# A change to a kernel

A Trainium2 kernel in raw Bass for eight cores. Each change is traced through the code before it is run; then its result is given, and at the end why.

## The inputs

From the reference program:

~~~python
kernel_name = 'mk_decoder_preln_d4_seqx_r8_9e159d'
~~~

The reference program's inputs, by name, type and shape, before any split over the cores:

~~~text
x: float32 [8, 256, 128]
ctx_1024: float32 [8, 64, 128]
mask_1xSxS2_if1: int32 [1, 256, 64]
L0_attn_Wq: float32 [128, 128]
L0_attn_Wk: float32 [128, 128]
L0_attn_Wv: float32 [128, 128]
L0_attn_Wo: float32 [128, 128]
L0_attn_norm_w: float32 [16]
L0_xattn_Wq: float32 [128, 128]
L0_xattn_bq: float32 [128]
L0_xattn_Wk: float32 [128, 128]
L0_xattn_bk: float32 [128]
L0_xattn_Wv: float32 [128, 128]
L0_xattn_bv: float32 [128]
L0_xattn_Wo: float32 [128, 128]
L0_xattn_bo: float32 [128]
L0_ffn_weight: float32 [128, 128]
L0_ffn_bias: float32 [128]
L1_attn_W_kv: float32 [128, 32]
L1_attn_g_kv: float32 [32]
L1_attn_W_kdec: float32 [32, 128]
L1_attn_W_vdec: float32 [32, 128]
L1_attn_W_q: float32 [128, 64]
L1_attn_W_qdec: float32 [64, 128]
L1_attn_W_krope: float32 [128, 512]
L1_attn_W_qrope: float32 [64, 512]
L1_attn_W_o: float32 [128, 128]
L1_ffn_centroids: float32 [16, 128]
L1_ffn_expert_biases: float32 [16]
L1_ffn_Wr: float32 [16, 128, 128]
L1_ffn_br: float32 [16, 128]
L1_ffn_Ws: float32 [2, 128, 128]
L1_ffn_bs: float32 [2, 128]
L2_attn_q_proj_weight: float32 [128, 128]
L2_attn_k_proj_weight: float32 [128, 128]
L2_attn_v_proj_weight: float32 [128, 128]
L2_attn_o_proj_weight: float32 [128, 128]
L2_xattn_Wq: float32 [128, 128]
L2_xattn_bq: float32 [128]
L2_xattn_Wk: float32 [128, 128]
L2_xattn_bk: float32 [128]
L2_xattn_Wv: float32 [128, 128]
L2_xattn_bv: float32 [128]
L2_xattn_Wo: float32 [128, 128]
L2_xattn_bo: float32 [128]
L2_ffn_router_w: float32 [64, 128]
L2_ffn_e_bias: float32 [64]
L2_ffn_gate_w: float32 [64, 128, 64]
L2_ffn_up_w: float32 [64, 128, 64]
L2_ffn_down_w: float32 [64, 64, 128]
L2_ffn_sh_gate_w: float32 [128, 256]
L2_ffn_sh_up_w: float32 [128, 256]
L2_ffn_sh_down_w: float32 [256, 128]
L3_attn_wq: float32 [128, 128]
L3_attn_wk: float32 [128, 128]
L3_attn_wv: float32 [128, 128]
L3_attn_wo: float32 [128, 128]
L3_attn_norm1_w: float32 [128]
L3_attn_norm2_w: float32 [128]
L3_attn_w1: float32 [512, 128]
L3_attn_w2: float32 [128, 512]
L3_attn_w3: float32 [512, 128]
L3_xattn_Wq: float32 [128, 128]
L3_xattn_bq: float32 [128]
L3_xattn_Aq: float32 [16, 128]
L3_xattn_Bq: float32 [128, 16]
L3_xattn_Wf: float32 [256, 128]
L3_xattn_bf: float32 [256]
L3_xattn_Af: float32 [16, 128]
L3_xattn_Bf: float32 [256, 16]
L3_xattn_Wp: float32 [128, 128]
L3_xattn_bp: float32 [128]
L3_xattn_Ap: float32 [16, 128]
L3_xattn_Bp: float32 [128, 16]
L3_ffn_Wr: float32 [8, 128]
L3_ffn_W1: float32 [8, 512, 128]
L3_ffn_b1: float32 [8, 512]
L3_ffn_W2: float32 [8, 128, 512]
L3_ffn_b2: float32 [8, 128]
~~~

## The kernel

This version passes the check below. Parts that the changes do not touch are left out, as marked.

~~~python
from contextlib import ExitStack, contextmanager
import numpy as np
import concourse.bass as bass
from concourse import mybir
F32 = mybir.dt.float32
F32R = mybir.dt.float32r
BF16 = mybir.dt.bfloat16
I32 = mybir.dt.int32
ALU = mybir.AluOpType
ACT = mybir.ActivationFunctionType
X = mybir.AxisListType.X
ds = bass.ds
P = 128
ALL = 8
B = 1
S = 256
T = S // P
ALL_TILES = ALL * T
C = 64
NEG = -1.0e30
LN_EPS = 1e-5
class Steps:
    def __init__(self, eng, sem, turn, per_turn):
        self.eng, self.sem, self.turn, self.per_turn, self.n = eng, sem, turn, per_turn, 0
    def done(self, instruction):
        instruction.then_inc(self.sem, 1)
        self.n += 1
    def settle(self):
        self.eng.wait_ge(self.sem, self.turn * self.per_turn + self.n)
    def close(self):
        assert self.n == self.per_turn, (self.n, self.per_turn)
@contextmanager
def layer(nc, net, name):
    with ExitStack() as own:
# ... lines 35 to 39 left out
        def sb(what, shape, dtype=F32):
            return own.enter_context(nc.sbuf_tensor(f"{name}_{what}", shape, dtype))
# ... lines 42 to 46 left out
        if held:
            held.close()
        net.retired = (sems, kept)
ROOT_STEPS = 8
SEED, TUNED = 0x5F1FFFF9, (0.703952253, 2.38924456)
def inverse_root(own, v, y, a):
    dve = own.eng
    own.done(dve.tensor_scalar(y.bitcast(I32), v.bitcast(I32), 1, None, ALU.logical_shift_right))
    own.settle()
    own.done(dve.tensor_scalar(y.bitcast(I32), y.bitcast(I32), -1, SEED, ALU.mult, ALU.add))
    own.settle()
    for factor, constant in ((TUNED[0], TUNED[0] * TUNED[1]), (0.5, 1.5)):
        own.done(dve.tensor_tensor(a, y, y, ALU.mult))
        own.settle()
        own.done(dve.scalar_tensor_tensor(a, a, -factor, v, ALU.mult, ALU.mult))
        own.settle()
        own.done(dve.scalar_tensor_tensor(y, a, constant, y, ALU.add, ALU.mult))
        own.settle()
def norm_steps(tiles):
    return tiles + 1 + ROOT_STEPS
NORM_STEPS = norm_steps(T)
def norm_scales(dve, net, sem, some=slice(0, T), before=0):
    tiles = some.stop - some.start
    own = Steps(dve, sem, 1, before)
    for n in range(some.start, some.stop):
        own.done(dve.bn_aggr(net.moments[:, n, :], net.stats[:, n, :]))
    own.settle()
    v = net.norm_a[:, some]
    own.done(dve.tensor_scalar(v, net.var[:, some], 1.0, LN_EPS, ALU.mult, ALU.add))
# ... lines 76 to 81 stand in the diff
        dve.tensor_scalar(h[:, t, :].unsqueeze(1), net.x[:, ds(n, 1), :], net.mean[:, ds(n, 1)], net.rstd[:, ds(n, 1)],
                          ALU.subtract, ALU.mult).then_inc(ready, 1)
def residual(own, net, b, y, tiles=T):
    dve = own.eng
    rows = net.x[:, ds(b * tiles, tiles), :]
    own.done(dve.tensor_tensor(rows, rows, y, ALU.add))
    own.settle()
    for t in range(tiles):
        own.done(dve.bn_stats(net.stats[:, ds(b * tiles + t, 1), :], net.x[:, ds(b * tiles + t, 1), :]))
RESIDUAL_STEPS = 1 + T
def keep_warm(pe, net, times, bank=7):
    for _ in range(times):
        pe.matmul(net.psum[:, bank, :], net.zeros_bf[:, 0:P], net.zeros_bf[:], start=True, stop=True)
def make_constants(pool, net, made):
    consts = net.weights["consts"]
    pool.wait_ge(net.loaded["consts"], 16)
    pool.tensor_copy(net.ident_bf, net.ident).then_inc(made, 1)
    for wide, field, times in ((net.late_keys, "late_keys", 4), (net.early_queries, "early_queries", 4),
                               (net.late_context, "late_context", 8), (net.early_rows, "early_rows", 2)):
        n = consts[field].shape[1]
        pool.tensor_copy(wide[:].rearrange("p (g s) -> p g s", s=n),
                         consts[field].unsqueeze(1).to_broadcast([P, times, n])).then_inc(made, 1)
# ... lines 104 to 110 stand in the diff
def in_turns(eng, steps):
    first = -max(lead for lead, _, _ in steps)
    last = max(turns - lead for lead, _, turns in steps)
    for turn in range(first, last):
        for lead, step, turns in steps:
            if 0 <= turn + lead < turns:
                step(turn + lead)
def linear_attention_and_cross(nc, net):
    H, D, G = 8, 16, 2
    J = H // G
    DUO, FIRST = 2, 4
    E1 = D + 1
    w, wx, w8 = net.weights["L0_attn"], net.weights["L0_xattn"], net.weights["L0_ffn"]["W"]
    CROSS, TT, PREPARE = ALL // DUO, DUO * T, ALL
# ... lines 125 to 128 left out
    with layer(nc, net, "l0a") as (sem, sb):
# ... lines 130 to 137 left out
        ROWS = DUO * T * H
        raw, sq = sb("raw", [P, 2, ROWS, E1]), sb("sq", [P, 2, ROWS, E1])
        var, den, rms, tmp = (sb(n, [P, ROWS]) for n in ("var", "den", "rms", "tmp"))
# ... lines 141 to 147 left out
        keep, penalty = sb("keep", [P, T, C]), sb("penalty", [P, T, C])
# ... lines 149 to 160 left out
        moments, cleared, made, norm_step, centred = sem("moments"), sem("cleared"), sem("made"), sem("norm_step"), sem("centred")
# ... lines 162 to 167 left out
        rms_steps, tail_steps = 3 + ROOT_STEPS, 1 + DUO * T
# ... lines 169 to 186 left out
        with nc.Block(no_gpsimd_drain=True) as block:
            @block.gpsimd
            def _(pool):
# ... lines 190 to 195 left out
                make_constants(pool, net, made)
                for b in range(ALL):
                    duo = b // DUO
                    rows = slice(b % DUO * T * H, (b % DUO + 1) * T * H)
# ... lines 200 to 202 left out
                    pool.tensor_tensor(sq[:, duo % 2, rows], raw[:, duo % 2, rows], raw[:, duo % 2, rows], ALU.mult).then_inc(squared, 1)
# ... lines 204 to 361 left out
            def _(act):
                def normal_turn(b):
                    act.wait_ge(centred, 1 if T * (b + 1) <= FIRST else 2)
                    act.wait_ge(hT_psum, max(b - 1, 0))
                    for t in range(T):
                        n = b * T + t
                        act.activation(h[:, b % 2, t, :], net.x[:, n, :], ACT.Identity, bias=nmr[:, n:n + 1],
                                       scale=net.rstd[:, n:n + 1]).then_inc(h_ready, 1)
# ... lines 370 to 412 left out
                def x_normal_turn(c):
# ... lines 414 to 416 left out
                    for t in range(TT):
                        n = c * TT + t
                        act.activation(x_h[:, c % 2, t, :], net.x[:, n, :], ACT.Identity, bias=x_nmr[:, n:n + 1],
                                       scale=net.rstd[:, n:n + 1]).then_inc(x_h_ready, 1)
# ... lines 421 to 444 left out
            def _(dve):
                def centre(some):
                    dve.wait_ge(norm_step, norm_steps(FIRST) + (norm_steps(ALL_TILES - FIRST) if some.start else 0))
                    dve.scalar_tensor_tensor(nmr[:, some], net.mean[:, some], -1.0, net.rstd[:, some], ALU.mult, ALU.mult).then_inc(centred, 1)
                for n in range(ALL_TILES):
                    if n % (ALL_TILES // X_LOADS) == 0:
                        dve.wait_ge(net.loaded[f"x{n * X_LOADS // ALL_TILES}"], 16)
                    dve.bn_stats(net.stats[:, n, :], net.x[:, n, :]).then_inc(moments, 1)
                    if n + 1 == FIRST:
                        dve.wait_ge(moments, n + 1)
                        norm_scales(dve, net, norm_step, slice(0, FIRST))
# ... lines 456 to 459 left out
                dve.wait_ge(moments, ALL_TILES)
                norm_scales(dve, net, norm_step, slice(FIRST, ALL_TILES), norm_steps(FIRST))
                centre(slice(FIRST, ALL_TILES))
                quantising = Steps(dve, quant_step, 0, SCALE_STEPS + 1 + QUANT_STEPS)
# ... lines 464 to 468 left out
                quantising.close()
# ... lines 470 to 482 left out
                def rows_turn(b):
# ... lines 484 to 486 left out
                    own = Steps(dve, rms_step, duo, rms_steps)
                    dve.wait_ge(squared, DUO * (duo + 1))
                    dve.wait_ge(on_ready, duo)
                    own.done(dve.tensor_reduce(var[:], sq[:, duo % 2, :, 0:D], X, ALU.add))
                    own.done(dve.tensor_scalar(den[:].unsqueeze(2), sq[:, duo % 2, :, D:E1], 1.0, LN_EPS, ALU.max, ALU.mult))
                    own.settle()
                    own.done(dve.scalar_tensor_tensor(var[:], var[:], 1.0 / D, den[:], ALU.mult, ALU.add))
                    own.settle()
                    inverse_root(own, var[:], rms[:], tmp[:])
                    own.close()
                def final_turn(b):
                    if b % DUO == DUO - 1:
                        duo = b // DUO
                        own = Steps(dve, tail_step, duo, tail_steps)
                        dve.wait_ge(y_psum, duo + 1)
                        residual(own, net, duo, y_ps.rearrange("p (t d) -> p t d", d=P), DUO * T)
                        own.close()
                def x_scales(some, before):
                    norm_scales(dve, net, x_norm_step, some, before)
                    dve.wait_ge(x_norm_step, before + norm_steps(some.stop - some.start))
                    dve.scalar_tensor_tensor(x_nmr[:, some], net.mean[:, some], -1.0, net.rstd[:, some], ALU.mult, ALU.mult).then_inc(x_centred, 1)
# ... lines 508 to 511 left out
                def mask_turn(_):
                    dve.wait_ge(net.loaded["mask"], 16)
                    dve.tensor_scalar(keep[:], net.mask[:], 0, None, ALU.not_equal).then_inc(mask_ready, 1)
                    dve.wait_ge(mask_ready, 1)
                    dve.tensor_scalar(penalty[:], keep[:], -1.0, 1.0e9, ALU.add, ALU.mult).then_inc(mask_ready, 1)
# ... lines 517 to 523 left out
                def x_score_turn(c):
                    own = Steps(dve, x_s_step, c, 2)
                    by_batch = [v.rearrange("p (j c) -> p j c", j=DUO) for v in (x_s_ps(c), x_s[:, c % 2].rearrange("p t c -> p (t c)"))]
                    both = [m[:].rearrange("p t c -> p (t c)").unsqueeze(1).to_broadcast([P, DUO, T * C]) for m in (keep, penalty)]
# ... lines 528 to 536 left out
                    own.close()
                    dve.tensor_reduce(nmax[:, c % 2], x_s[:, c % 2], X, ALU.max, negate=True).then_inc(max_ready, 1)
                def x_final_turn(c):
# ... lines 540 to 543 left out
                    own = Steps(dve, x_tail_step, c, 2 * TT)
                    for t in range(TT):
                        rows = net.x[:, c * TT + t, :]
                        own.done(dve.scalar_tensor_tensor(rows, x_y_ps(c)[:, t * P:(t + 1) * P], x_rden[:, t:t + 1], rows, ALU.mult, ALU.add))
                    for t in range(TT):
                        dve.wait_ge(x_tail_step, own.turn * own.per_turn + t + 1)
                        own.done(dve.bn_stats(net.stats[:, c * TT + t, :], net.x[:, c * TT + t, :]))
                    own.close()
# ... lines 552 to 562 left out
def in_turn(eng, steps, turns=B):
    leads = [lead for lead, _ in steps]
    for b in range(-max(0, *leads), turns - min(0, *leads)):
        for lead, step in steps:
# ... lines 567 to 579 left out
def head_attention(nc, net, name, rows, pair_rope=False, latent=False):
# ... lines 581 to 586 left out
    with layer(nc, net, name) as (sem, sb):
# ... lines 588 to 597 left out
        if pair_rope:
# ... lines 599 to 614 left out
        norm_step, h_ready, hT_psum, hT_ready = sem("norm_step"), sem("h_ready"), sem("hT_psum"), sem("hT_ready")
# ... lines 616 to 619 left out
        s2_psum, s2_read, o_psum, oT_ready, oTT_psum = sem("s2_psum"), sem("s2_read"), sem("o_psum"), sem("oT_ready"), sem("oTT_psum")
        inverted, on_ready, onT_psum, onT_ready, y_psum = sem("inverted"), sem("on_ready"), sem("onT_psum"), sem("onT_ready"), sem("y_psum")
        kept, tail_step = sem("kept"), sem("tail_step")
        hT_ps, q_ps, k_ps, v_ps = ps[:, 4, 0:S], ps[:, 5, :], ps[:, 6, :], ps[:, 7, 0:T * P]
        if latent:
            hT_ps, q_ps, k_ps, v_ps = ps[:, 6, 0:S], ps[:, 0, :], ps[:, 2, :], ps[:, 3, 0:T * P]
            kv_ps, low_ps, kvT_ps = ps[:, 5, 0:T * RANK_KV], ps[:, 7, 0:S], ps[0:RANK_KV, 1, 0:S]
            rope_ps = tuple(tuple(ps[:, at:at + 2, :].rearrange("p a (g s) -> p (a g) s", s=S) for at in banks) for banks in ((0, 2), (6, 4)))
        mT_ps = ps[:, 7, :].bitcast(BF16)[:, 0:4 * P]
        out_ps = (ps[:, 1, :], ps[:, 0, :])
        rows_ps = (ps[:, 3, :], ps[:, 2, :])
        cols_ps, y_ps = (ps[:, 5, 0:P], ps[:, 4, 0:P]), (ps[:, 7, 0:P], ps[:, 6, 0:P])
        def lane(i):
            return slice(32 * i, 32 * i + 32)
# ... lines 634 to 639 stand in the diff
                pool.wait_ge(q_ready, 1)
                pool.tensor_tensor(qz[:], qT[:].unsqueeze(1).to_broadcast([P, 4, S]), of_lane.unsqueeze(2).to_broadcast([P, 4, S]),
                                   ALU.mult).then_inc(qz_ready, 1)
                if pair_rope:
                    for t in range(T):
                        pool.tensor_scalar(net.y[:, t, :], net.x[:, t, :], net.mean[:, t:t + 1], net.rstd[:, t:t + 1],
                                           ALU.subtract, ALU.mult).then_inc(kept, 1)
            @block.tensor
            def _(pe):
                keep_warm(pe, net, 9)
                def scores(bank, queries, keys, masked):
                    if masked:
                        for i in range(4):
                            pe.matmul(ps[:, bank + i, :], ident_bf, net.late_keys[:], start=True, stop=False)
# ... lines 654 to 736 left out
                else:
                    if pair_rope:
                        pe.wait_ge(scaled, 1)
                    last = pe.matmul(k_ps[:, 0:S], k_w, hT[:], start=True, stop=True)
                    if pair_rope:
# ... lines 742 to 744 left out
                    if pair_rope:
# ... lines 746 to 783 left out
            def _(act):
                if pair_rope:
# ... lines 786 to 789 left out
                if latent:
# ... lines 791 to 798 left out
                    act.wait_ge(root_step, 1 + ROOT_STEPS)
# ... lines 800 to 804 left out
                if not pair_rope:
# ... lines 806 to 808 left out
                for c in range(3 if pair_rope else 2):
                    act.activation(kz[:, c, :], kT[:], ACT.Copy, scale=of_lane[:, c:c + 1]).then_inc(kz_ready, 1)
                act.wait_ge(v_psum, 1)
                act.copy(v1[:, :, :, 0:D8], v_ps.rearrange("p (t h d) -> p t h d", t=T, h=H16)).then_inc(v_ready, 1)
                act.wait_ge(mT_psum, 1)
                act.copy(mz[:, 1, :], mT_ps).then_inc(mz_ready, 1)
                for i in range(6):
                    act.wait_ge(s2_psum, i + 1)
                    bank = (4, 0, 4)[i // 2] + 2 * (i % 2)
                    act.activation(p[:, i // 2, 8 * (i % 2):8 * (i % 2) + 8, :],
                                   ps[:, bank:bank + 2, :].rearrange("p a (h s) -> p (a h) s", s=P), ACT.Exp, scale=scale).then_inc(s2_read, 1)
                act.wait_ge(o_psum, 2)
                act.wait_ge(oT_ready, 1)
                act.copy(oT[:, 0, :], out_ps[0]).then_inc(oT_ready, 1)
                act.wait_ge(onT_psum, 1)
                act.copy(onT[:, 1, :], cols_ps[1]).then_inc(onT_ready, 1)
                act.wait_ge(onT_psum, 2)
                act.copy(onT[:, 0, :], cols_ps[0]).then_inc(onT_ready, 1)
# ... lines 827 to 837 stand in the diff
                                      ALU.subtract, ALU.mult).then_inc(h_ready, 1)
                dve.wait_ge(net.loaded[name], 16)
                if pair_rope:
                    own = Steps(dve, rope_step, 0, 4)
                    for n, (src, arrived, out, ready) in enumerate(((k_ps, k_psum, kT, k_ready), (q_ps, q_psum, qT, q_ready))):
                        dve.wait_ge(arrived, 1)
                        own.done(dve.tensor_tensor(turned[:, n, :], src[:, 0:S], w["cosT"], ALU.mult))
                        own.done(dve.tensor_tensor(across[:, n, :], src[:, S:2 * S], w["sinT"], ALU.mult))
                        own.settle()
                        dve.tensor_tensor(out[:], turned[:, n, :], across[:, n, :], ALU.add).then_inc(ready, 1)
                    own.close()
                else:
                    if latent:
                        own = Steps(dve, root_step, 0, 1 + ROOT_STEPS)
                        dve.wait_ge(squared, T)
                        own.done(dve.tensor_scalar(power[:], power[:], 1.0 / RANK_KV, RANK_EPS, ALU.mult, ALU.add))
                        own.settle()
                        inverse_root(own, power[:], power_root[:], power_tmp[:])
                        own.close()
# ... lines 857 to 866 left out
                for c in range(3 if pair_rope else 2, 4):
# ... lines 868 to 883 left out
                own = Steps(dve, m_step, 0, 9)
# ... lines 885 to 893 left out
                own.close()
# ... lines 895 to 898 left out
                for n, t in enumerate((1, 0)):
                    dve.wait_ge(oTT_psum, n + 1)
                    found = rows_ps[t].rearrange("p (h e) -> p h e", e=32)
                    dve.reciprocal(rden[:, t], found[:, :, D8:D8 + 1]).then_inc(inverted, 1)
                    dve.wait_ge(inverted, n + 1)
                    dve.tensor_tensor(o[:, t], found[:, :, 0:D8], rden[:, t].to_broadcast([P, H16, D8]), ALU.mult).then_inc(on_ready, 1)
                own = Steps(dve, tail_step, 0, 2 * T)
                if pair_rope:
                    dve.wait_ge(kept, T)
                for n, t in enumerate((1, 0)):
                    dve.wait_ge(y_psum, n + 1)
                    own.done(dve.tensor_tensor(rows[:, t, :], rows[:, t, :], y_ps[t], ALU.add))
                    own.settle()
                    own.done(dve.bn_stats(net.stats[:, t, :], rows[:, t, :]))
# ... lines 913 to 930 stand in the diff
    own.done(dve.tensor_tensor(rows, rows, y, ALU.add))
    own.settle()
    own.done(dve.tensor_tensor(rows, rows, bias.unsqueeze(1).to_broadcast([P, tiles, P]), ALU.add))
    own.settle()
    for t in range(tiles):
        own.done(dve.bn_stats(net.stats[:, ds(b * tiles + t, 1), :], net.x[:, ds(b * tiles + t, 1), :]))
def cross_attention(nc, net, name):
    w = net.weights[name]
    lora = "Aq" in w
    scale = D8 ** -0.5
    R = 16
    ident, ident_bf = net.ident, net.ident_bf
    ps = net.psum
    with layer(nc, net, name) as (sem, sb):
        norm_step, cleared = sem("norm_step"), sem("cleared")
# ... lines 946 to 963 left out
        kb_ready, kb2_ready, vb_ready = sem("kb_ready"), sem("kb2_ready"), sem("vb_ready")
        s1_psum, s1_read, m_step, m_ready = sem("s1_psum"), sem("s1_read"), sem("m_step"), sem("m_ready")
        mT_psum, mT_ready, s2_psum, s2_read = sem("mT_psum"), sem("mT_ready"), sem("s2_psum"), sem("s2_read")
        o_psum, oT_ready, oTT_psum, on_ready = sem("o_psum"), sem("oT_ready"), sem("oTT_psum"), sem("on_ready")
        onT_psum, onT_ready, y_psum, tail_step, inverted = sem("onT_psum"), sem("onT_ready"), sem("y_psum"), sem("tail_step"), sem("inverted")
        final_steps = RESIDUAL_STEPS + 1
        def slot(i):
            return ps[:, 2 * i:2 * i + 2, :]
        o_ps = ps[:, 4, :].rearrange("p (g s) -> p g s", s=S)
        oTT_ps = ps[:, 5, :]
        hT_ps, q_ps = ps[:, 6, 0:S], ps[:, 6, S:2 * S]
        mT_ps = ps[:, 4, :].bitcast(BF16)[:, 0:S]
        onT_ps, y_ps = ps[:, 7, 0:S], ps[:, 7, S:2 * S]
        low_parts = (("Wq", "Aq", "Bq"), ("Wk", "Af", "Bk"), ("Wv", "Af", "Bv"), ("Wo", "Ap", "Bp"))
# ... lines 978 to 983 stand in the diff
                pool.memset(vb[0:C, :, 2 * D8:2 * D8 + 1], 1.0).then_inc(cleared, 1)
                pool.memset(vb[C:P, :, 2 * D8 + 1:2 * D8 + 2], 1.0).then_inc(cleared, 1)
                def spread_keys(b, out, ready, n):
                    pool.wait_ge(marked, 2 * b + n)
                    pool.tensor_tensor(mark[:], net.head_rows[:, 0:1], net.head_rows[:, 1:2], ALU.add).then_inc(marked, 1)
                    pool.tensor_tensor(out[:], kT[:, ds(b * C, C)].unsqueeze(1).to_broadcast([P, H16, C]),
                                       net.head_rows.unsqueeze(2).to_broadcast([P, H16, C]), ALU.mult).then_inc(ready, 1)
                def keys_turn(b):
                    pool.wait_ge(s1_psum, T * b)
                    spread_keys(b, kb, kb_ready, 0)
                def values_turn(b):
                    pool.wait_ge(o_psum, b)
                    for j in range(2):
                        pool.wait_ge(vb_ready, 2 * b + j)
                        pool.wait_ge(kb_ready, b + 1)
                        rows = slice(C * j, C * j + C)
                        pool.tensor_copy(vb[rows, :, D8 * j:D8 * j + D8],
                                         v[rows, ds(b, 1), :].rearrange("p a (g j d) -> p (a g) j d", j=2, d=D8)[:, :, j, :]).then_inc(vb_ready, 1)
# ... lines 1002 to 1108 left out
                    act.activation(pT[:, 4 * i:4 * i + 4, :], slot(i).rearrange("p a (c s) -> p (a c) s", c=2), ACT.Exp,
                                   scale=scale).then_inc(s2_read, 1)
                def output_turn(b):
                    act.wait_ge(o_psum, b + 1)
                    act.copy(oT[:], o_ps).then_inc(oT_ready, 1)
                def final_turn(b):
                    act.wait_ge(onT_psum, b + 1)
                    act.copy(onT[:], onT_ps).then_inc(onT_ready, 1)
                in_turn(act, [(-1, output_turn), (1, input_turn), (0, maxima_turn), (0, lambda b: exponents(b, 0)),
                              (-1, final_turn), (1, query_turn), (0, lambda b: exponents(b, 1))])
            @block.vector
            def _(dve):
                dve.wait_ge(net.loaded[name], 16)
                if lora:
# ... lines 1123 to 1129 stand in the diff
                def input_turn(b):
                    dve.wait_ge(hT_psum, b)
                    normalise(dve, net, b, h, h_ready)
                def score_turn(b):
                    for t in range(T):
                        dve.wait_ge(s1_psum, T * b + t + 1)
                        dve.tensor_reduce(nmax[:, t, :], slot(t).rearrange("p a (h c) -> p (a h) c", c=C), X, ALU.max,
                                          negate=True).then_inc(s1_read, 1)
                    dve.wait_ge(s1_read, T * (b + 1))
                    dve.wait_ge(cleared, 4)
                    split_maxima(dve, b, nmax, nrest, mparts, m_step, m_ready)
                def rows_turn(b):
                    dve.wait_ge(oTT_psum, b + 1)
                    ov = oTT_ps.rearrange("p (g e) -> p g e", e=32)
# ... lines 1144 to 1147 left out
                def final_turn(b):
                    dve.wait_ge(y_psum, b + 1)
                    own = Steps(dve, tail_step, b, final_steps)
                    residual_biased(own, net, b, y_ps.rearrange("p (t d) -> p t d", t=T), w["bo"])
                    own.close()
# ... lines 1153 to 1158 left out
class Router:
# ... lines 1160 to 1204 left out
    def vector(self, dve):
        own = Steps(dve, self.step, 0, 0)
# ... lines 1207 to 1259 left out
def mixture(nc, net, name, E=0, take=0, groups=0, normed=None, kind="gated", shared=0, rows=None):
    PAIR, RING, WEIGHTS_AT, DOWN_FROM, LAG = 2, 8, 1, 6, 2
# ... lines 1262 to 1268 left out
    steps = own_first + units // PAIR
    per_row = 2 if gated else 1
    with layer(nc, net, name) as (sem, sb):
# ... lines 1272 to 1275 left out
        norm_step, h_ready, hT_psum, hT_ready = sem("norm_step"), sem("h_ready"), sem("hT_psum"), sem("hT_ready")
# ... lines 1277 to 1279 left out
        if E:
            wT = sb("wT", [E, S])
            n_spread = units if gated else E
            spread = sb("spread", [P, n_spread, S])
            router = Router(name, w, E, take, groups, normed, sem, sb)
            wT_psum, wT_ready, w_stored, spread_loaded = sem("wT_psum"), sem("wT_ready"), sem("w_stored"), [sem(f"spread_loaded{q}") for q in range(4)]
        y_ps, hT_ps = ps[:, 0, 0:S], ps[:, 1, 0:S]
        logits_ps, wT_ps, rows_ps = ps[:, 2, 0:T * E], ps[0:E, 3, 0:S], ps[:, 3, 0:S]
        def up_ps(n, j):
            return ps[:, 4 + 2 * j + n % 2, :]
        def piece(n, j, i):
            u = PAIR * n + j
            if n < own_first:
                return w["shared"][:, (u * parts + i) * P:(u * parts + i + 1) * P]
            return experts[:, u - shared, i * P:(i + 1) * P]
# ... lines 1295 to 1300 stand in the diff
                        for n in range(own_first, steps):
                            pool.wait_ge(act_ready, n + 1)
                            pool.wait_ge(spread_loaded[PAIR * (n - own_first) // (units // 4)], 32)
                            u = PAIR * (n - own_first)
                            pool.tensor_tensor(hidden[:, n % RING], hidden[:, n % RING], spread[:, u:u + PAIR, :], ALU.mult).then_inc(hidden_ready, 1)
                    else:
                        for n in range(steps):
                            pool.wait_ge(act_ready, n + 1)
                            pool.wait_ge(spread_loaded[0], 16)
                            e = PAIR * n * E // units
                            pool.tensor_tensor(hidden[:, n % RING], hidden[:, n % RING],
                                               spread[:, e:e + 1, :].to_broadcast([P, PAIR, S]), ALU.mult).then_inc(hidden_ready, 1)
            if E:
                @block.sync
                def _(sp):
# ... lines 1316 to 1328 left out
            def _(pe):
# ... lines 1330 to 1341 left out
                def down(n):
                    pe.wait_ge(hidden_ready, n + 1)
                    for j in range(PAIR):
                        last = pe.matmul(y_ps, piece(n, j, parts - 1), hidden[:, n % RING, j, :], start=not started,
                                         stop=(n == steps - 1 and j == PAIR - 1))
# ... lines 1347 to 1358 left out
                for n in range(steps):
# ... lines 1360 to 1372 left out
                while late < steps:
# ... lines 1374 to 1381 left out
            def _(act):
# ... lines 1383 to 1400 left out
                        act.wait_ge(router.shifted, 1)
                    act.activation(router.scores[:], router.raw[:], ACT.Sigmoid if groups else ACT.Exp).then_inc(router.scored, 1)
                for n in range(steps):
                    step(n)
                    if E and n == own_first + WEIGHTS_AT:
                        act.wait_ge(wT_psum, 1)
                        act.copy(wT[:], wT_ps).then_inc(wT_ready, 1)
                act.wait_ge(down_done, steps)
                act.copy(yT[:], y_ps).then_inc(yT_ready, 1)
            @block.vector
            def _(dve):
                dve.wait_ge(net.loaded[name], 16)
                if rows:
                    rows.scales(dve, norm_step)
# ... lines 1415 to 1422 stand in the diff
                    if n >= RING:
                        dve.wait_ge(down_done, n - RING + 1)
                    dve.tensor_tensor(hidden[:, n % RING].rearrange("p j s -> p (j s)"), gate[:, n % 2].rearrange("p j s -> p (j s)"),
                                      up_ps(n, 1), ALU.mult).then_inc(act_ready, 1)
                    if n < own_first:
                        dve.wait_ge(act_ready, n + 1)
                        dve.sem_inc(hidden_ready, 1)
                if E:
                    dve.wait_ge(router.set_up, 3 if groups else 2)
                    router.gather(dve, 0, logits_ps.rearrange("p (t e) -> p t e", t=T))
                    router.vector(dve)
                if gated:
                    for n in range(steps):
                        gated_step(n)
                own = Steps(dve, tail_step, 0, 1 + T + (1 if rows else 0))
                x2 = net.x[:, 0:T, :]
                if rows:
# ... lines 1440 to 1443 left out
                own.close()
def l1_mixture(nc, net):
# ... lines 1446 to 1450 left out
    HELD = 3
    with layer(nc, net, name) as (sem, sb):
        router = Router(name, w, E, 2, 0, None, sem, sb)
        h, hT = sb("h", [P, T, P]), sb("hT", [P, S])
        wT = sb("wT", [E, S])
        acc = sb("acc", [P, T, P])
        bias = sb("bias", [P, P])
        norm_step, h_ready, hT_psum, hT_ready = sem("norm_step"), sem("h_ready"), sem("hT_psum"), sem("hT_ready")
        quad_psum, shared_psum, wT_psum, wT_ready, bias_psum = sem("quad_psum"), sem("shared_psum"), sem("wT_psum"), sem("wT_ready"), sem("bias_psum")
        acc_step, tail_step = sem("acc_step"), sem("tail_step")
        hT_ps, logits_ps, wT_ps = ps[:, 7, 0:S], ps[:, 7, S:S + T * E], ps[0:E, 7, 0:S]
        shared_ps, bias_ps = ps[:, 6, 0:S], ps[:, 6, S:2 * S]
        def quad_ps(q, t):
            return ps[:, (2 * q + t) % (2 * HELD), :]
# ... lines 1465 to 1470 stand in the diff
                keep_warm(pe, net, 9)
                pe.wait_ge(net.loaded[name], 16)
                pe.wait_ge(h_ready, T)
                for t in range(T):
                    last = pe.transpose(hT_ps[:, t * P:(t + 1) * P], h[:, t, :], ident)
                last.then_inc(hT_psum, 1)
                pe.wait_ge(hT_ready, 1)
                for t in range(T):
                    last = pe.matmul(logits_ps[:, t * E:(t + 1) * E], hT[:, t * P:(t + 1) * P], w["router"], start=True, stop=True)
                last.then_inc(router.logits_psum, 1)
                def quad(q):
                    pe.wait_ge(net.loaded[f"L1_ffn_experts{q}"], 16)
                    for t in range(T):
                        rhs = experts[:, WIDE * q:WIDE * (q + 1), :].rearrange("p e o -> p (e o)")
# ... lines 1485 to 1498 left out
                    last = pe.matmul(bias_ps[:, t * P:(t + 1) * P], wT[:, t * P:(t + 1) * P], w["ybias"], start=True, stop=True)
                last.then_inc(bias_psum, 1)
                pe.wait_ge(acc_step, T * (1 + WIDE))
                quad(HELD)
                keep_warm(pe, net, 3, 7)
            @block.scalar
            def _(act):
                act.wait_ge(hT_psum, 1)
                act.copy(hT[:], hT_ps).then_inc(hT_ready, 1)
                act.wait_ge(router.raw_ready, 1)
                act.wait_ge(router.shifted, 1)
                act.activation(router.scores[:], router.raw[:], ACT.Exp).then_inc(router.scored, 1)
                act.wait_ge(wT_psum, 1)
                act.copy(wT[:], wT_ps).then_inc(wT_ready, 1)
# ... lines 1513 to 1520 stand in the diff
                tail = Steps(dve, tail_step, 0, 2 + T)
                dve.wait_ge(h_ready, T)
                for t in range(T):
                    own.done(dve.tensor_tensor(acc[:, t, :], h[:, t, :], net.x[:, t, :], ALU.add))
                tail.done(dve.tensor_tensor(bias[:], w["bs"][:, 0:P], w["bs"][:, P:2 * P], ALU.add))
                router.gather(dve, 0, logits_ps.rearrange("p (t e) -> p t e", t=T))
                router.vector(dve)
                dve.wait_ge(router.routed, 1)
                for q in range(QUADS):
                    for e in range(WIDE):
                        for t in range(T):
                            if e == 0:
                                dve.wait_ge(quad_psum, T * q + t + 1)
                            n = q * WIDE + e
# ... lines 1535 to 1549 left out
                own.close()
                tail.done(dve.tensor_copy(net.x[:, 0:T, :], acc[:]))
                tail.settle()
                for t in range(T):
                    tail.done(dve.bn_stats(net.stats[:, t, :], net.x[:, t, :]))
                tail.close()
# ... lines 1556 to 1559 left out
def whole_cross(nc, net, name, batches, per):
    TURNS, TT, SS = batches // per, per * T, per * S
# ... lines 1562 to 1566 left out
    with layer(nc, net, name) as (sem, sb):
        norm_step = sem("norm_step")
# ... lines 1569 to 1574 left out
        keep, penalty = sb("keep", [P, T, C]), sb("penalty", [P, T, C])
# ... lines 1576 to 1589 left out
        with nc.Block(no_gpsimd_drain=True) as block:
# ... lines 1591 to 1678 left out
            def _(dve):
                norm_scales(dve, net, norm_step, slice(0, batches * T))
                if projected:
                    dve.wait_ge(net.loaded[name], 16)
                    dve.wait_ge(net.loaded["mask"], 16)
                    dve.tensor_scalar(keep[:], net.mask[:], 0, None, ALU.not_equal).then_inc(mask_ready, 1)
                    dve.wait_ge(mask_ready, 1)
                    dve.tensor_scalar(penalty[:], keep[:], -1.0, 1.0e9, ALU.add, ALU.mult).then_inc(mask_ready, 1)
# ... lines 1687 to 1693 left out
                def score_turn(b):
                    own = Steps(dve, s_step, b, 2 * per if projected else 1)
                    dve.wait_ge(s_psum, b + 1)
                    scores = s_ps.rearrange("p (t c) -> p t c", t=TT)
                    if projected:
                        for j in range(per):
                            own.done(dve.scalar_tensor_tensor(s[:, j * T:(j + 1) * T, :], scores[:, j * T:(j + 1) * T, :], scale, keep[:], ALU.mult, ALU.mult))
# ... lines 1701 to 1713 left out
                def final_turn(b):
                    own = Steps(dve, tail_step, b, tail_steps)
                    dve.wait_ge(y_psum, b + 1)
                    rows = y_ps.rearrange("p (t d) -> p t d", t=TT)
                    if projected:
                        residual_biased(own, net, b, rows, w["bo"], TT)
                    else:
                        residual(own, net, b, rows, TT)
                    own.close()
# ... lines 1723 to 1750 left out
def quantised_linear(nc, net):
    TURNS, TT, SS = B, T, S
    w = net.weights["L0_ffn"]
    ps = net.psum
    with layer(nc, net, "L0_ffn") as (sem, sb):
# ... lines 1756 to 1763 left out
        norm_step, h_ready, max_step, scale_step, amax_ready, amax_psum = (
            sem("norm_step"), sem("h_ready"), sem("max_step"), sem("scale_step"), sem("amax_ready"), sem("amax_psum"))
# ... lines 1766 to 1770 left out
        with nc.Block(no_gpsimd_drain=True) as block:
# ... lines 1772 to 1797 left out
            def _(dve):
                norm_scales(dve, net, norm_step, slice(0, ALL_TILES))
                dve.wait_ge(norm_step, norm_steps(ALL_TILES))
                own = Steps(dve, max_step, 0, 4)
                for n in range(2):
                    own.done(dve.tensor_tensor(ends[:, n, :], net.ends[:, n, :], net.mean, ALU.subtract))
                own.settle()
                for n in range(2):
                    own.done(dve.tensor_tensor(ends[:, n, :], ends[:, n, :], net.rstd[:], ALU.mult))
                own.settle()
                own.close()
                dve.tensor_reduce(amax[:], ends[:].rearrange("p n t -> p (n t)"), X, ALU.max, apply_absolute_value=True).then_inc(amax_ready, 1)
                normalise(dve, net, 0, h, h_ready)
                own = Steps(dve, scale_step, 0, SCALE_STEPS + 1)
# ... lines 1812 to 1814 left out
                own.close()
                dve.wait_ge(h_ready, T)
                def quantise_turn(b):
                    own = Steps(dve, quant_step, b, 1 + QUANT_STEPS)
# ... lines 1819 to 1821 left out
                    quantise(own, v[:], power[:], hq[:])
                    own.close()
                    dve.sem_inc(hq_ready, 1)
                def final_turn(b):
                    own = Steps(dve, tail_step, b, 1 + TT)
                    dve.wait_ge(scale_step, SCALE_STEPS + 1)
                    dve.wait_ge(y_psum, b + 1)
                    dve.scalar_tensor_tensor(y[:], y_ps.rearrange("p (t d) -> p t d", t=TT), both[:],
                                             w["bias"].unsqueeze(1).to_broadcast([P, TT, P]), ALU.mult, ALU.add).then_inc(y_read, 1)
                    dve.wait_ge(y_read, b + 1)
                    residual(own, net, b, y[:], TT)
                    own.close()
                in_turn(dve, [(1, quantise_turn), (0, final_turn)], TURNS)
def l1_attention(nc, net):
    head_attention(nc, net, "L1_attn", net.x[:, 0:T, :], latent=True)
# ... lines 1837 to 1858 stand in the diff
            dve.scalar_tensor_tensor(h[:, t, :].unsqueeze(1), self.net.y[:, n, :], self.net.root2[:, n], self.w["norm2_w"].unsqueeze(1),
                                     ALU.mult, ALU.mult).then_inc(ready, 1)
def l3_attention(nc, net):
    head_attention(nc, net, "L3_attn", net.y, pair_rope=True)
    mixture(nc, net, "L3_attn_ffn", kind="gated", shared=4, rows=SecondNorm(net))
LAYERS = {
    "L0_attn": linear_attention_and_cross, "L0_ffn": quantised_linear,
    "L1_attn": l1_attention, "L1_xattn": l1_cross, "L1_ffn": l1_mixture,
    "L2_attn": l2_attention, "L2_xattn": l2_cross, "L2_ffn": l2_mixture,
    "L3_attn": l3_attention, "L3_xattn": l3_cross, "L3_ffn": l3_mixture,
}
def prologue(nc, net, held):
    def keep(name, shape, dtype):
        return held.enter_context(nc.sbuf_tensor(name, shape, dtype))
    net.ident_bf = keep("ident_bf", [P, P], BF16)[:]
    net.late_keys, net.early_queries = keep("late_keys", [P, 4 * P], BF16), keep("early_queries", [P, 4 * P], BF16)
    net.late_context, net.early_rows = keep("late_context", [P, 8 * C], BF16), keep("early_rows", [P, 2 * C], BF16)
    net.of_pair = keep("of_pair", [P, 8, P], BF16)
    net.w_quantised, net.w_inverse = keep("w_quantised", [P, P], BF16), keep("w_inverse", [P, 1], F32)
    net.ctxT = keep("ctxT", [P, ALL * C], F32)
    net.ctxT2 = keep("ctxT2", [P, B, 2 * C], F32)
# ... lines 1880 to 1885 stand in the diff
def program(nc, inputs, fields, out, names=tuple(LAYERS)):
    with ExitStack() as held:
        class net:
            pass
        net.psum = held.enter_context(nc.psum_tensor("psum", [P, 8, 512], F32))
        net.x = held.enter_context(nc.sbuf_tensor("x", [P, ALL_TILES, P], F32))
        net.loaded = {}
        net.stats = held.enter_context(nc.sbuf_tensor("stats", [P, ALL_TILES, 6], F32))
        net.moments = held.enter_context(nc.sbuf_tensor("moments", [P, ALL_TILES, 2], F32))
        net.mean, net.var = net.moments[:, :, 0], net.moments[:, :, 1]
        net.rstd, net.norm_a, net.norm_b, net.root2 = (
            held.enter_context(nc.sbuf_tensor(name, [P, ALL_TILES], F32)) for name in ("rstd", "norm_a", "norm_b", "root2"))
        net.ends = held.enter_context(nc.sbuf_tensor("ends", [P, 2, ALL_TILES], F32))
        net.y = held.enter_context(nc.sbuf_tensor("y", [P, T, P], F32))
        net.mask = held.enter_context(nc.sbuf_tensor("mask", [P, T, C], I32))
        net.weights, net.experts, net.retired = {}, {}, ([], None)
        net.ctx = held.enter_context(nc.sbuf_tensor("ctx", [P, ALL * C // P, P], F32))
        net.ctx_rows = held.enter_context(nc.sbuf_tensor("ctx_rows", [C, B, P], F32))
        packs = [n for n in fields if n in ("ident", "consts") or {"L3_attn_ffn": "L3_attn", "L0_xattn": "L0_attn"}.get(n, n) in names]
        tiles = {}
        for name in packs:
            width = inputs[name].shape[1]
            tiles[name] = held.enter_context(nc.sbuf_tensor(f"w_{name}", [P, width], F32))
            net.weights[name] = {f: tiles[name][0:rows, at:at + n] for f, (rows, at, n) in fields[name].items()}
# ... lines 1910 to 1912 left out
        net.ident = net.weights["ident"]["ident"]
        net.tril_kq = net.weights["consts"]["tril_kq"]
        net.ctx_dram = inputs["ctx"]
        net.scratch = nc.dram_tensor("scratch", (64, S), F32, kind="Internal").ap()
# ... lines 1917 to 2046 left out
def expert_layouts(a, name):
# ... lines 2048 to 2050 left out
    if name == "L2_ffn":
        E, D, H = a["L2_ffn_gate_w"].shape
# ... lines 2053 to 2091 left out
~~~

## The check

Each version is built for the chip and then run in the instruction-level simulator with its race detector on. The run must end, and the outputs must be finite and agree with the reference within bounds. A version can fail by a data race, a semaphore race, a deadlock, NaN or inf, wrong values, a read of memory that it has not written, or a refusal by the build. The simulator fills memory that was never written with NaN and refuses most reads of bytes that still belong to an earlier tile. The race detector takes semaphore waits and drains, with what follows from them, as order. Queue order serves between TensorE's matmuls and transposes, except in the row-tile case below; on another engine it does not order a compute instruction's write after an earlier compute instruction's read, whatever the distance. It also counts as data races, when nothing orders them, two engines on one PSUM bank and 32-partition quadrant, reads included; two matmuls from different row tiles of one tiling mode into one bank and quadrant; and two Pool instructions in which different Q7 cores both read or both write the same 16 partitions, the cores being counted from each operand's start partition. A wait on an engine's compute instruction covers its earlier compute instructions. Most reads of SBUF or PSUM bytes last written under another tensor's name are refused, padding included.

## Change 1, to the kernel above

~~~diff
--- before.py
+++ after.py
@@ -76,6 +76,19 @@
     own.settle()
     inverse_root(own, v, net.rstd[:, some], net.norm_b[:, some])
     assert own.n == norm_steps(tiles)
+POWER_STEPS, TWOFOLD_STEPS = T + 2, T + 3
+def norm_moments(dve, net, sem):
+    for t in range(T):
+        dve.bn_aggr(net.moments[:, t, :], net.stats[:, t, :]).then_inc(sem, 1)
+def norm_powers(pool, net, sem, twofold=False):
+    v, var = net.norm_a, net.var[:, 0:T]
+    n, steps = (2 * T, TWOFOLD_STEPS) if twofold else (T, POWER_STEPS)
+    pool.wait_ge(sem, T)
+    pool.tensor_scalar(v[:, 0:T], var, 1.0, LN_EPS, ALU.mult, ALU.add).then_inc(sem, 1)
+    if twofold:
+        pool.tensor_scalar(v[:, T:2 * T], var, 1.0 + LN_EPS, LN_EPS * LN_EPS, ALU.mult, ALU.add).then_inc(sem, 1)
+    pool.wait_ge(sem, steps - 1)
+    pool.tensor_tensor(net.rstd[:, 0:n], v[:, 0:n], net.minus_half[:, 0:n], ALU.pow).then_inc(sem, 1)
 def normalise(dve, net, b, h, ready, tiles=T):
     for t in range(tiles):
         n = b * tiles + t
@@ -104,7 +117,8 @@
     pool.memset(net.ones_bf[:], 1.0).then_inc(made, 1)
     pool.memset(net.mparts[:], 0.0).then_inc(made, 1)
     pool.memset(net.v1[:], 0.0).then_inc(made, 1)
-    pool.wait_ge(made, 8)
+    pool.memset(net.minus_half[:], -0.5).then_inc(made, 1)
+    pool.wait_ge(made, 9)
     pool.memset(net.v1[:, :, :, D8:D8 + 1], 1.0).then_inc(made, 1)
     pool.tensor_copy(net.of_pair[:].rearrange("p g (j c) -> p (g j) c", j=2),
                      consts["of_head"].unsqueeze(2).to_broadcast([P, 16, C])).then_inc(made, 1)
@@ -634,6 +648,7 @@
         with nc.Block(no_gpsimd_drain=True) as block:
             @block.gpsimd
             def _(pool):
+                norm_powers(pool, net, norm_step, twofold=pair_rope)
                 if latent:
                     pool.wait_ge(turned_ready, 2)
                     pool.tensor_tensor(k_rope[:], turned[:, 0], across[:, 0], ALU.add).then_inc(roped, 1)
@@ -827,11 +842,11 @@
             @block.vector
             def _(dve):
                 if pair_rope:
-                    twofold_scales(dve, net, norm_step)
+                    norm_moments(dve, net, norm_step)
                     dve.wait_ge(norm_step, TWOFOLD_STEPS)
                 else:
-                    norm_scales(dve, net, norm_step)
-                    dve.wait_ge(norm_step, NORM_STEPS)
+                    norm_moments(dve, net, norm_step)
+                    dve.wait_ge(norm_step, POWER_STEPS)
                 rstd = net.rstd[:, T:2 * T] if pair_rope else net.rstd[:, 0:T]
                 for t in range(T):
                     dve.tensor_scalar(h[:, t, :], net.x[:, t, :], net.mean[:, t:t + 1], rstd[:, t:t + 1],
@@ -913,18 +928,6 @@
                 own.close()
 def l2_attention(nc, net):
     head_attention(nc, net, "L2_attn", net.x)
-TWOFOLD_STEPS = T + 2 + ROOT_STEPS
-def twofold_scales(dve, net, sem):
-    own = Steps(dve, sem, 0, TWOFOLD_STEPS)
-    v, var = net.norm_a, net.var[:, 0:T]
-    for t in range(T):
-        own.done(dve.bn_aggr(net.moments[:, t, :], net.stats[:, t, :]))
-    own.settle()
-    own.done(dve.tensor_scalar(v[:, 0:T], var, 1.0, LN_EPS, ALU.mult, ALU.add))
-    own.done(dve.tensor_scalar(v[:, T:2 * T], var, 1.0 + LN_EPS, LN_EPS * LN_EPS, ALU.mult, ALU.add))
-    own.settle()
-    inverse_root(own, v[:, 0:2 * T], net.rstd[:, 0:2 * T], net.norm_b[:, 0:2 * T])
-    own.close()
 def residual_biased(own, net, b, y, bias, tiles=T):
     dve = own.eng
     rows = net.x[:, ds(b * tiles, tiles), :]
@@ -978,6 +981,7 @@
         with nc.Block(no_gpsimd_drain=True) as block:
             @block.gpsimd
             def _(pool):
+                norm_powers(pool, net, norm_step)
                 pool.memset(vb[:], 0.0).then_inc(cleared, 1)
                 pool.memset(mparts[:], 0.0).then_inc(cleared, 1)
                 pool.wait_ge(cleared, 2)
@@ -1123,7 +1127,7 @@
                     dve.wait_ge(low_psum, 4)
                     for n, (full, _, _) in enumerate(low_parts):
                         dve.scalar_tensor_tensor(W[full], ps[:, 0, n * P:(n + 1) * P], 1.0 / R, w[full], ALU.mult, ALU.add).then_inc(low_ready, 1)
-                norm_scales(dve, net, norm_step)
+                norm_moments(dve, net, norm_step)
                 for b in range(B):
                     dve.wait_ge(v_psum, b + 1)
                     dve.tensor_tensor(v[:, b, :], ps[:, 3 + b % 2, 0:P], w["bv"], ALU.add).then_inc(v_ready, 1)
@@ -1295,6 +1299,10 @@
         with nc.Block(no_gpsimd_drain=True) as block:
             @block.gpsimd
             def _(pool):
+                if rows:
+                    rows.powers(pool, norm_step)
+                else:
+                    norm_powers(pool, net, norm_step)
                 if E:
                     router.constants(pool)
                     if gated:
@@ -1415,8 +1423,8 @@
                     dve.wait_ge(norm_step, rows.STEPS)
                     rows.rows(dve, 0, h, h_ready)
                 else:
-                    norm_scales(dve, net, norm_step)
-                    dve.wait_ge(norm_step, NORM_STEPS)
+                    norm_moments(dve, net, norm_step)
+                    dve.wait_ge(norm_step, POWER_STEPS)
                     normalise(dve, net, 0, h, h_ready)
                 def gated_step(n):
                     dve.wait_ge(gate_ready, n + 1)
@@ -1465,6 +1473,7 @@
         with nc.Block(no_gpsimd_drain=True) as block:
             @block.gpsimd
             def _(pool):
+                norm_powers(pool, net, norm_step)
                 router.constants(pool)
             @block.tensor
             def _(pe):
@@ -1513,8 +1522,8 @@
             @block.vector
             def _(dve):
                 dve.wait_ge(net.loaded[name], 16)
-                norm_scales(dve, net, norm_step)
-                dve.wait_ge(norm_step, NORM_STEPS)
+                norm_moments(dve, net, norm_step)
+                dve.wait_ge(norm_step, POWER_STEPS)
                 dve.wait_ge(router.set_up, 2)
                 normalise(dve, net, 0, h, h_ready)
                 own = Steps(dve, acc_step, 0, T * (E + 4))
@@ -1837,22 +1846,24 @@
 class SecondNorm:
     def __init__(self, net):
         self.net, self.w = net, net.weights["L3_attn_ffn"]
-    STEPS = T + 3 + ROOT_STEPS
+    STEPS = T + 4
     def scales(self, dve, sem):
         net = self.net
-        own = Steps(dve, sem, 0, self.STEPS)
-        a, b, mean = net.norm_a[:, 0:T], net.norm_b[:, 0:T], net.mean[:, 0:T]
         for t in range(T):
-            own.done(dve.bn_aggr(net.moments[:, t, :], net.stats[:, t, :]))
+            dve.bn_aggr(net.moments[:, t, :], net.stats[:, t, :]).then_inc(sem, 1)
+    def powers(self, pool, sem):
+        net = self.net
+        a, mean = net.norm_a[:, 0:T], net.mean[:, 0:T]
+        own = Steps(pool, sem, 0, self.STEPS)
+        own.n = T
         own.settle()
-        own.done(dve.tensor_tensor(a, mean, mean, ALU.mult))
+        own.done(pool.tensor_tensor(a, mean, mean, ALU.mult))
         own.settle()
-        own.done(dve.tensor_tensor(a, a, net.var[:, 0:T], ALU.add))
+        own.done(pool.tensor_tensor(a, a, net.var[:, 0:T], ALU.add))
         own.settle()
-        own.done(dve.tensor_scalar(a, a, 1.0, LN_EPS, ALU.mult, ALU.add))
+        own.done(pool.tensor_scalar(a, a, 1.0, LN_EPS, ALU.mult, ALU.add))
         own.settle()
-        inverse_root(own, a, net.root2[:, 0:T], b)
-        own.close()
+        own.done(pool.tensor_tensor(net.root2[:, 0:T], a, net.minus_half[:, 0:T], ALU.pow))
     def rows(self, dve, b, h, ready):
         for t in range(T):
             n = ds(b * T + t, 1)
@@ -1880,6 +1891,7 @@
     net.head_rows, net.of_lane = net.weights["consts"]["head_rows"], net.weights["consts"]["of_lane"]
     net.ones_bf = keep("ones_bf", [P, P], BF16)
     net.zeros_bf = keep("zeros_bf", [P, 4 * P], BF16)
+    net.minus_half = keep("minus_half", [P, 2 * T], F32)
     net.v1 = keep("v1", [P, T, H16, 32], F32)
     net.mparts = keep("mparts", [P, T, 4 * (P + 1)], BF16)
 X_LOADS = 4
~~~

### Trace

1. The diff, hunk by hunk.
 - After `norm_scales`: adds `norm_moments` (DVE `bn_aggr` into `net.moments`) and `norm_powers` (Pool: `net.norm_a`, `net.rstd`, semaphore `norm_step`).
 - `make_constants`: memset of `net.minus_half`, and the wait goes from `made` 8 to 9.
 - `head_attention`: Pool gains `norm_powers(..., twofold=pair_rope)`; DVE swaps `twofold_scales`/`norm_scales` for `norm_moments` and waits for `TWOFOLD_STEPS` or `POWER_STEPS`. `twofold_scales` is deleted.
 - `cross_attention`: Pool gains `norm_powers`; DVE's `norm_scales` becomes `norm_moments`.
 - `mixture`: Pool gains `rows.powers` or `norm_powers`; DVE waits for `POWER_STEPS`.
 - `l1_mixture`: the same pair of changes.
 - `SecondNorm`: `STEPS = T + 4`, root computed on Pool.
 - `prologue`: `minus_half` [P, 4] F32.

2. Counts in `norm_powers`, with T = 2. Plain: `bn_aggr` gives 2, Pool waits for 2, `tensor_scalar` gives 3, the wait for `steps - 1` = 3 passes, `pow` gives 4 = `POWER_STEPS`. Twofold: 2, then 3 and 4 from the two `tensor_scalar`s, a wait for 4, then 5 = `TWOFOLD_STEPS`. The two scalars write `v[:, 0:2]` and `v[:, 2:4]`, which are disjoint. The wait for 2 can be met only by DVE, because Pool's own increments come after it. No semaphore race appears here.

3. `SecondNorm.powers`: `own.n = T`, and `settle` waits for 2. `mean*mean` gives 3, the add 4, the scalar 5, each followed by a settle, and `pow` gives 6 = `T + 4`. `mixture` waits for `rows.STEPS` = 6 before `rows.rows`. The values agree: (mean² + var + eps)^-0.5. `close()` is no longer called, and the count is still exact.

4. Is `made` counted rightly? `ident_bf` is 1, the four wide copies bring it to 5, then `ones_bf`, `mparts` and `v1` bring it to 8, and `minus_half` makes 9. The wait for 9 therefore covers the zeroing of `v1` before its ones are written. Waits on `made` by other engines, if any, are left out and are not guessed at.

5. Are the operands legal? Everything Pool touches here (`net.var`, `net.mean`, `net.norm_a`, `net.rstd`, `net.root2`, `minus_half`) is SBUF F32, all starting at partition 0, so each Q7 core keeps its own 16 partitions and no PSUM is involved. On `ALU.pow` as a Pool `tensor_tensor` operation the Trainium skill does not say; no printed line indicates a refusal. `minus_half` is filled in the L0 layer, before any later reader, and `minus_half[:, 0:4]` fits its width. It costs 16 bytes per partition.

6. `head_attention` ordering. DVE issues two `bn_aggr`s, then `dve.wait_ge(norm_step, POWER_STEPS)` or `TWOFOLD_STEPS`. The last increment is Pool's `pow`, so `net.rstd` has landed when DVE reads it, and the moments too, since Pool had waited on them. In the pair case Pool later reads `net.rstd` for `net.y` after `pool.wait_ge(q_ready, 1)`. `q_ready` comes from DVE after its `TWOFOLD_STEPS` wait, so Pool's own write is ordered by that chain.

7. `mixture` and `l1_mixture`: the replaced wait stands directly before `normalise` (in `l1_mixture` with `router.set_up` between). Can placing `norm_powers` before `router.constants` make a cycle? Pool waits only for DVE's two `bn_aggr`s, and DVE issues those before waiting on Pool's later `set_up`. In `l1_mixture`, `dve.wait_ge(net.loaded[name], 16)` comes first and depends on a load. No cycle is visible.

8. `cross_attention`: what did the removed call wait for? `norm_scales` ends in `inverse_root`, whose loop ends with `own.settle()` after writing `y = net.rstd`. With `Steps(dve, sem, 1, 0)` that settle waits for 11 on `norm_step`. That wait was inside the removed call; the replacement `norm_moments` contains none, only two `bn_aggr(...).then_inc(sem, 1)`.

9. Does another line take its place before DVE reads `net.rstd`? The sequence after `norm_moments(dve, net, norm_step)` is `dve.wait_ge(v_psum, b + 1)`, the `v` bias add, then the `def`s run through `in_turn`. `input_turn(0)` executes `dve.wait_ge(hT_psum, 0)`, which is met at once, and `normalise(dve, net, 0, h, h_ready)`. `normalise` is a bare loop: for t = 0 and 1 it reads `net.mean[:, ds(n, 1)]` and `net.rstd[:, ds(n, 1)]`, with no wait inside. The hunk adds no `POWER_STEPS` wait here, unlike the other three layers.

10. Could `v_psum` carry the order? It is named for the V product, which lands in `ps[:, 3 + b % 2, 0:P]`. PE's lines are left out, but the product comes from the context and needs no normalised row; nothing printed ties it to Pool's `pow`. The wait `dve.wait_ge(cleared, 4)` would follow Pool's queue past `norm_powers`, but it sits in `score_turn`, which needs `s1_psum`, and scores need the queries made from `h`. It comes after the read.

11. The dve lines after `final_turn` are left out. If they held an old `wait_ge(norm_step, NORM_STEPS)`, the target would be 2 + 1 + 8 = 11 against only 4 increments, and DVE would stop there. The diff alters none of them, and the old call needed no such wait because it settled itself. So the printed lines leave Pool's write of `net.rstd[:, 0:2]` and DVE's read of the same bytes on two engines with no semaphore between them. The moments have a similar gap: DVE reads `net.mean`, just written by its own `bn_aggr`, without a printed wait on that write. The vector-engine page of the Trainium skill warns that a same-engine read after write is not made safe by the drain.

12. Weighing. The missing wait in `cross_attention` is structural: every schedule leaves the `net.rstd` accesses unordered, so the race detector should report it when that layer runs. Stale `rstd` values from the preceding layer would also spoil the results, but the race is met first. A hang through an unseen `NORM_STEPS` wait is the lesser alternative, and a refusal of `pow` is less likely still. The forecast is a data race on `net.rstd`.

Verdict before the run: it fails with a data race (chance of passing: 5 in 100).

### Result

The version failed with a data race.

~~~text
RaceCondition: Single-core race (core 0)
READ(moments) without proper synchronization with prior op WRITE(moments) which is DVE instruction #447, but this READ is only synchronized with DVE instructions through #446.
Prior Instruction I-2986 : DVE BNStatsAggregate wait:S[loaded_L2_xattn]>=16 out=[dt.float32@moments_set:[[32, 128], [1, 2]]] in=[dt.float32@stats_set:[[96, 128], [1, 6]]]  update:S[L2_xattn_norm_step]++1 layer=L2_xattn
Current Instruction I-2991 : DVE TensorScalarPtr wait:S[L2_xattn_hT_psum]>=0 out=[dt.float32@L2_xattn_h_set:[[256, 128], [1, 128]]] in=[dt.float32@x_set:[[2048, 128], [1, 128]], dt.float32@moments_set:[[32, 128], [2, 1]], dt.float32@rstd_set:[[16, 128], [1, 1]]] op0=AluOpType.subtract reverse0=False op1=AluOpType.mult reverse1=False apply_transpose=False is_tensor_scalar_addr=False is_scalar_tensor_tensor=False is_tensor_tensor_scan=False negate_second_output=False  update:S[L2_xattn_h_ready]++1 layer=L2_xattn
~~~

## Trying a fix

Steps 8, 9 and 11 found this: DVE I-2991 in `L2_xattn` reads `moments` while synchronized only through DVE #446, not I-2986, #447; its `rstd` read is equally open. Waiting for `POWER_STEPS` beside `norm_moments`, as the sibling layers do, covers both.

~~~diff
--- before.py
+++ after.py
@@ -1129,4 +1129,5 @@
                         dve.scalar_tensor_tensor(W[full], ps[:, 0, n * P:(n + 1) * P], 1.0 / R, w[full], ALU.mult, ALU.add).then_inc(low_ready, 1)
                 norm_moments(dve, net, norm_step)
+                dve.wait_ge(norm_step, POWER_STEPS)
                 for b in range(B):
                     dve.wait_ge(v_psum, b + 1)
~~~

Count 4 needs both `bn_aggr` increments, the `tensor_scalar` and the `pow`, so `moments` and `rstd` are settled before `normalise`. Pool runs `norm_powers` first and needs only the two DVE increments, so no cycle arises. The remaining risk is a fault that this race hid in the later layers, such as the twofold or `SecondNorm` path in L3; their printed counts of 5 and 6 balance, so a pass is likely. Chance of passing: 88 in 100.

The patched version passed the check.

The pass confirms that the wait for `POWER_STEPS` cures the race at the printed call site in the simulator; the patched version was not run on a chip. The change is kept whole, Pool's `pow` included. The wait adds slightly more order than `normalise` needs: it also holds back the `v` bias add, as the last settle inside `norm_scales` did before the change. The start of `input_turn`, before `normalise`, is another place for it.

## Why change 1 failed

The deciding rule comes from the message and the vector-engine page of the Trainium skill: DVE program order and the DRAIN do not make a same-engine read after write safe. Before the change, the settles inside `norm_scales` protected both `net.mean` and `net.rstd`. On a chip the `moments` pair might escape, since that page says one intervening DVE op removes the staleness it measured; the `rstd` read is not ordered after Pool's `pow`, so stale scales are possible there (not run). The message does not name that pair, but it bears this out: Pool issues `pow` after its wait for both `bn_aggr`s, so a chain of waits from `pow` to I-2991 would have ordered the `moments` read too.

The trace in hindsight. The forecast of a data race was right. Steps 8 and 9 decided it and hold. Step 11 noted the `moments` gap that the message names, but only as "a similar gap"; step 12 put the report on `net.rstd`, so it misjudged which of the two pairs would be met first. Steps 4, 10 and 11 touched left-out lines and said so. Step 11's doubt about a leftover `NORM_STEPS` wait is settled: `norm_step` ends at 4 in the patched version's `cross_attention`, so a wait for 11 there would have hung, and the version passed. The open `ALU.pow` doubt of step 5 is settled for the build and the simulator, since the patched version keeps every `pow` of the change and passes.

To carry over. When a helper that settles its own semaphore is split between two engines, check at every call site that waits or drains, with what follows from them, order each of the consumer's reads after the other engine's write of those bytes, and also after the consumer engine's own earlier writes of what it reads.
